# A change to a kernel

A Trainium2 kernel in raw Bass. Each change is traced through the code before it is run; then its result is given, and at the end why.

## The inputs

From the reference program:

~~~python
kernel_name = 'mk_vit_tower_postln_d1_tok_img256_r4_409163'
~~~

The reference program's inputs, by name, type and shape:

~~~text
x: float32 [8, 64, 128, 64]
L0_tok_W: float32 [64, 1152]
L0_ffn_router_w: float32 [8, 64]
L0_ffn_w1: float32 [8, 64, 64]
L0_ffn_b1: float32 [8, 64]
L0_ffn_w2: float32 [8, 64, 64]
L0_ffn_b2: float32 [8, 64]
~~~

## The kernel

This version passes the check below. Parts that the changes do not touch are left out, as marked.

~~~python
import math
from contextlib import ExitStack
import numpy as np
import concourse.bass as bass
from concourse import mybir
F32 = mybir.dt.float32
F16 = mybir.dt.float16
BF16 = mybir.dt.bfloat16
ALU = mybir.AluOpType
ACT = mybir.ActivationFunctionType
AX = mybir.AxisListType
B, C, T, V = 8, 64, 128, 64
PATCH, STRIDE = 16, 8
NP = (T + STRIDE - PATCH) // STRIDE + 1
NM = T // STRIDE
NF = 2 * (PATCH // 2 + 1)
FH = NF // 2
D = 64
E = 8
HALF = STRIDE // 2
BP = B // 2
NT = BP * NP
NTOK = 128 * NT
QC = 1024
NQ = NTOK // QC
PAIRS = NT // 2
BATCHES = ((0, 1), (1, 3), (3, 5), (5, 8))
BATCH_AT = (3, 12, 21)
BUSY_AHEAD, BUSY_BEHIND = 7, 6
LATE_SQUARES = {10: 6, 16: 7}
LATE_HIGHS = {5: 4, 13: 5, 25: 6, 34: 7}
LATE_NORMS = {12: 6, 18: 7}
NS = NQ * NT
NC = NQ * PAIRS
SLOT_BANK = (0, 2)
def slot_of(s):
    return s % 2
def sums_bank(q):
    return 4 + 2 * ((q + 1) % 2)
def sums_part_at(q):
    return 17 if q < NQ - 1 else 3
def batch_of(g):
    return [n for n, (a, b) in enumerate(BATCHES) if a <= g < b][0]
(SUM_HH, LEAST, INV_H, MINUS_MEAN, MEAN8, VAR_H, VAR_S, COV, SUM8, OF_H, OF_S, VAR_OUT, INV_OUT, KAPPA, SHARE, DEN,
 SUM_SS, SUM_HS, NORM, INV, ALPHA, ONE, TWO, VAR) = range(24)
ROWS = 24
NPAIR = E // 2
G = 8
NG = NT // G
TP = G // 2
HID = NPAIR * 128
BLK = TP * 128
PARTS = 3
STEPS = 12
PIECES = [(z, 0, TP) for z in range(NG - 1)] + [(NG - 1, 0, TP // 2), (NG - 1, TP // 2, TP)]
MASKS = 2 * PARTS
XR = 5
XLEN = (NM + 1) * HALF * V
X_SLOT = (0, 1, 2, 3, 4, 0, 1, 2)
X_TURN = (1, 1, 1, 1, 1, 2, 2, 2)
X_BEHIND = {5: 1, 6: 2, 7: 3}
SHARED_TAPS = [()] + 5 * [(0, 1, 2, 3)] + 2 * [(1, 2, 3)]
SHARED = [(b, s) for b in range(B) for s in SHARED_TAPS[b]]
ROW12 = 12 * 2 * V
SLOTS = 8
TAP_ORDER = (0, 2, 1, 3)
CONSTS = 128 + HALF * SLOTS + E + D + 1 + G + MASKS
HALVES = HID + 128
def constants():
    c = np.zeros((128, CONSTS + 128 + HALVES // 2), np.float32)
    c[:, 0:128] = np.eye(128)
    for half in range(2):
        rows = slice(64 * half, 64 * half + 64)
        for n, s in enumerate(TAP_ORDER):
            at = 128 + SLOTS * n
            for f in range(PATCH // 4):
                a = 2 * math.pi * f * (HALF * half + s) / PATCH
                c[rows, at + f] = math.cos(a) / math.sqrt(PATCH)
                c[rows, at + SLOTS // 2 + f] = -math.sin(a) / math.sqrt(PATCH)
            a = 2 * math.pi * (PATCH // 4) * (HALF * half + s) / PATCH
            c[rows, at + SLOTS // 2] = (-math.sin(a) if s % 2 else math.cos(a)) / math.sqrt(PATCH)
    at = 128 + HALF * SLOTS
    c[:, at:at + E] = np.arange(E) - E
    at += E
# ... lines 85 to 105 left out
def tower(nc, x, W, router_w, w1, b1, w2, b2, consts, out):
    ctx = ExitStack()
    with ctx:
        def sb(name, shape, dt):
            return ctx.enter_context(nc.sbuf_tensor(name, shape, dt))
        def sem(name):
            return ctx.enter_context(nc.semaphore(name))
# ... lines 113 to 124 left out
        sel, ident16 = sel_ident[:, 0:HID], sel_ident[:, HID:HALVES]
# ... lines 126 to 131 left out
        probs = ring[:, 0:8 * QC].rearrange("p (i q) -> p i q", i=8)
# ... lines 133 to 137 left out
        hilo, lohi = (big[:, i * NTOK // 2:(i + 1) * NTOK // 2].bitcast(F16) for i in range(2))
# ... lines 139 to 151 left out
        rowsum = sb("rowsum", [128, NQ * NT], F32)
# ... lines 153 to 155 left out
        w1s = sb("w1s", [128, HID], F32)
# ... lines 157 to 162 left out
        b1s = sb("b1s", [128, NPAIR], F32)
        def x_at(b):
            if X_SLOT[b] < 3:
                slot = ring[:, X_SLOT[b] * XLEN:(X_SLOT[b] + 1) * XLEN]
            else:
                slot = (both_f if X_SLOT[b] == 3 else big)[:, 0:XLEN]
            return slot.rearrange("p (m s v) -> p m s v", m=NM + 1, s=HALF)
        def x_beyond(i):
            return x_at(i)[:, NM, :, :]
        def x_around(b, s):
            even = x_at(b)[:, 0:NM:2, s, :]
            return bass.AP(even.tensor, even.offset, (even.ap[0], even.ap[1], even.ap[1][:1] + (2,), even.ap[2]))
        def differences(s):
            piece = (h[:, NT - 2 * G:NT, :].rearrange("p j o -> p (j o)"), sums[:, NTOK - 2048:NTOK - 1024], sums[:, NTOK - 1024:NTOK],
                     big[:, NTOK - 1024:NTOK])[s]
            return piece.rearrange("p (j e v) -> p j e v", j=NM // 2, e=2)
        hT = big[:, 0:NTOK // 2]
        comb = sb("comb", [128, 2, TP, 128], F16)
        combT = sb("combT", [128, 2, BLK], F16)
        late = ring[:, 0:15 * 512].rearrange("p (i t) -> p i t", t=512)
        hid, hidc = late[:, 0:4], late[:, 4:8]
# ... lines 184 to 187 left out
        ps = ctx.enter_context(nc.psum_tensor("ps", [128, 4096], F32))
        def bank(i, n=1):
            return ps[:, 512 * i:512 * (i + n)]
        def pieces_of(z):
            return [w for w, piece in enumerate(PIECES) if piece[0] == z]
        def result_bank(z, p):
            return bank(7) if z == NG - 1 and p >= TP // 2 else bank(4 + z % 2)
        def part_bank(x, b):
            return bank(sums_bank(x) + b) if x < NQ - 1 else bank(5 + b)
# ... lines 197 to 200 left out
        s_hilo = [sem(f"s_hilo{i}") for i in range(2)]
        s_lohi = [sem(f"s_lohi{i}") for i in range(2)]
# ... lines 203 to 206 left out
        s_prod, s_prodev, s_tr, s_h = (sem(n) for n in ("s_prod", "s_prodev", "s_tr", "s_h"))
        s_ss, s_rt, s_f, s_fhi, s_fs = (sem(n) for n in ("s_ss", "s_rt", "s_f", "s_fhi", "s_fs"))
        s_sc, s_pr, s_lo, s_straight, s_ph, s_pv, s_oev = (sem(n) for n in ("s_sc", "s_pr", "s_lo", "s_straight", "s_ph", "s_pv", "s_oev"))
# ... lines 210 to 219 left out
        def chained(eng, s, base=0):
            n = [0]
            def then(ins):
                n[0] += 1
                ins.then_inc(s, 1)
                eng.wait_ge(s, base + n[0])
            return then
# ... lines 227 to 229 left out
        def _(sp):
            sp.dma_start(wraw, W.rearrange("o (g c) -> o g c", c=C)).then_inc(s_wg, 16)
            def swapped(i):
                sp.wait_ge(s_hilo[i % 2], 16 * (i // 2 + 1))
                at = slice(1024 * i, 1024 * i + 1024)
                for rows in (0, 64):
                    sp.dma_start(lohi[64 - rows:128 - rows, at], hilo[rows:rows + 64, at]).then_inc(s_lohi[i % 2], 16)
            def transposed(i):
                sp.wait_ge(s_fs, i + 1)
                if i >= 1:
                    swapped(i - 1)
                if i >= 2:
                    sp.wait_ge(s_lohi[i % 2], 32 * (i // 2))
                sp.dma_start_transpose(hilo[:, 1024 * i:1024 * i + 1024].rearrange("p (j t) -> p j t", t=128),
                                       fs[:, G * i:G * i + G, :].rearrange("p j o -> p (j o)")).then_inc(s_hilo[i % 2], 16)
            for b in range(B):
                if b in X_BEHIND:
# ... lines 247 to 255 left out
            for half in range(2):
# ... lines 257 to 259 left out
                with nc.allow_non_contiguous_dma(reason="512 floats"):
                    sp.dma_start(routers[rows, E * half:E * half + E], router_w.rearrange("e d -> d e")).then_inc(s_w, 16)
                sp.dma_start(w2s[rows], w2[half:E:2].rearrange("i k o -> k i o")).then_inc(s_w1r, 16)
                with nc.allow_non_contiguous_dma(reason="512 floats"):
                    sp.dma_start(b1s[rows], b1[half:E:2].rearrange("i k -> k i")).then_inc(s_w1r, 16)
            for w, (g, p0, p1) in enumerate(PIECES):
                if g < NG - 1:
# ... lines 267 to 275 left out
        def _(pool):
# ... lines 277 to 290 left out
            def sl(n):
                return slice(n * G, n * G + G)
            def wide(v):
                return v.unsqueeze(2).to_broadcast([128, G, D])
            def inverse_norm(i):
                pool.wait_ge(s_ss, i + 1)
                pool_ts(stat[:, LEAST, sl(i)], stat[:, SUM_HH, sl(i)], 1e-24, None, ALU.max).then_inc(s_least, 1)
                pool.wait_ge(s_least, i + 1)
                gt(stat[:, INV_H, sl(i)], stat[:, LEAST, sl(i)], minus_half, ALU.pow).then_inc(s_rt, 1)
# ... lines 300 to 309 left out
            def scalars(n):
                a, b = BATCHES[n]
                t = slice(a * G, b * G)
                def row(i):
                    return stat[:, i, t]
# ... lines 315 to 332 left out
                then(gt(row(NORM), row(NORM), row(SUM_SS), ALU.add))
                pool_ts(row(NORM), row(NORM), 1e-24, None, ALU.max).then_inc(s_n2, 1)
                pool.wait_ge(s_n2, n + 1)
                gt(row(INV), row(NORM), halves, ALU.pow).then_inc(s_inv, 1)
# ... lines 337 to 364 left out
        def _(pe):
# ... lines 366 to 381 left out
            def u_bank(b):
                return bank(2 * (b % 2))
            def both_rows(b, s):
                x_b, out_b = x_at(b), u_bank(b)
                first, second = weff[:, s, 0:D], weff[:, s, D:2 * D]
                reach = NM // 2 - 1
                mm(out_b[0:64, :], first, x_b[:, 0:NM:2, s, :], start=(s == 0), stop=False, skip_group_check=True)
                mm(out_b[64:128, :], first, x_b[:, 1:NM:2, s, :], start=(s == 0), stop=False, skip_group_check=True)
                mm(out_b[0:64, :], second, x_b[:, 1:NM:2, s, :], start=False, stop=(s == HALF - 1), skip_group_check=True)
                return mm(out_b[64:128, 0:V * reach], second, x_b[:, 2:1 + 2 * reach:2, s, :], start=False,
                          stop=(s == HALF - 1), skip_group_check=True)
            def shared_row(b, s):
                pe.wait_ge(s_diff, SHARED.index((b, s)) + 1)
                x_b, out_b, d = x_at(b), u_bank(b), differences(s)
                first_one = s == SHARED_TAPS[b][0]
                for e in range(2):
                    last = mm(out_b[64 * e:64 * e + 64, :], weff[:, s, D * e:D * e + D], d[:, :, e, :],
                              start=(s == 0), stop=(s == HALF - 1), skip_group_check=True)
                last.then_inc(s_taken, 1)
                for e in range(2):
                    last = mm(bank(2 * (b % 2) + 1)[64 * e:64 * e + 64, 0:256], wboth[:, s, :], x_b[:, 1 + 2 * e:NM:4, s, :],
                              start=first_one, stop=(s == HALF - 1), skip_group_check=True)
                return last
            def loaded(b):
                pe.wait_ge(s_xb[X_SLOT[b]], 16 * X_TURN[b])
                pe.wait_ge(s_xc[X_SLOT[b]], 16 * X_TURN[b])
            def kept_busy(n):
                for i in range(n):
                    mm(bank(7)[:, 0:256], zeros[:, 0:128], zeros, start=True, stop=True)
            def edge(b):
                return mm(u_bank(b)[64:128, V * (NM // 2 - 1):V * NM // 2], wedge[:, :], x_at(b)[:, NM - 1, HALF - 1, :],
                          start=False, stop=True, skip_group_check=True)
            def first_products():
                loaded(0)
                for n, s in enumerate(TAP_ORDER):
                    if n % 2 == 0:
                        pe.wait_ge(s_weff, n // 2 + 1)
                    if n == 3:
                        pe.wait_ge(s_wpad, 1)
                        mm(bank(7)[64:128, 0:D], both_halves, wpad[:, :], start=True, stop=True).then_inc(s_shift, 1)
                    both_rows(0, s)
                pe.wait_ge(s_clear, 3)
                pe.wait_ge(s_wedge, 1)
                edge(0).then_inc(s_prod, 1)
            def products(b):
                loaded(b)
                if b >= 2:
                    pe.wait_ge(s_prodev, b - 1)
                if b == 1:
                    pe.wait_ge(s_wboth, 1)
                for s in range(HALF):
                    if s in SHARED_TAPS[b]:
                        shared_row(b, s)
                    else:
                        both_rows(b, s)
                edge(b).then_inc(s_prod, 1)
            def tokens(i):
                bp, n0 = i // 2, 8 * (i % 2)
                pe.wait_ge(s_prodev, 2 * bp + 2)
                if i == 1:
                    pe.wait_ge(s_b2o, 1)
                if i >= 2:
                    pe.wait_ge(s_h, i - 1)
                for j in range(n0 // 2, n0 // 2 + 4):
                    for r in range(2):
                        rows = slice(64 * r, 64 * r + 64)
                        last = mm(bank(4 + i % 2 * 2 + r)[:, 64 * (j - n0 // 2):64 * (j - n0 // 2) + 64],
                                  prod[rows, bp, j, :, :].rearrange("p c v -> p (c v)"),
                                  ident[rows, rows], is_transpose=True, start=True, stop=True)
                for k in range(n0 // 4, n0 // 4 + 2):
                    for r in range(2):
                        rows = slice(64 * r, 64 * r + 64)
                        last = mm(bank(4 + i % 2 * 2 + r)[:, 256 + 64 * (k - n0 // 4):320 + 64 * (k - n0 // 4)],
                                  prod[rows, bp, NM // 2 + k, :, :].rearrange("p c v -> p (c v)"),
                                  ident[rows, rows], is_transpose=True, start=True, stop=True)
                last.then_inc(s_tr, 1)
            zeros = x_beyond(0).rearrange("p s v -> p (s v)")
            pe.wait_ge(s_clear, 1)
            kept_busy(BUSY_AHEAD)
            transposed_pairs()
            kept_busy(BUSY_BEHIND)
            first_products()
            products(1)
            pe.wait_ge(s_b2r, 32)
            mm(b2_rows, to_rows[:, :], b2raw[:, :], start=True, stop=True).then_inc(s_b2c, 1)
            for b in range(2, B):
                products(b)
                if b % 2 == 0:
                    tokens(b - 2)
                    tokens(b - 1)
            highs = (hilo[0:64, :], lohi[64:128, :])
            lows = (lohi[0:64, :], hilo[64:128, :])
            def scores(s):
                k, q0 = s % NT, s // NT * QC
                if s >= 2:
                    pe.wait_ge(s_pr, s - 1)
                for of_k, of_q in ((highs, highs), (highs, lows), (lows, highs)):
                    for m in (0, 64):
                        for r in range(2):
                            last = mm(bank(SLOT_BANK[slot_of(s)] + r)[m:m + 64, :],
                                      of_k[r][:, 128 * k + m:128 * k + m + 64],
                                      of_q[r][:, q0 + 512 * r:q0 + 512 * r + 512],
                                      start=(of_k is highs and of_q is highs), stop=(of_k is lows),
                                      skip_group_check=True)
                last.then_inc(s_sc, 1)
            def high_sums(g, crossed):
                pe.wait_ge(s_pr, 4 * g + 4)
                q = 2 * g // PAIRS
                if g % (PAIRS // 2) == 0 and q >= 2 and not crossed:
                    pe.wait_ge(s_spc, 2 * q - 2)
                    pe.wait_ge(s_cr, 2 * q - 2)
                for s in range(4 * g, 4 * g + 4):
                    for m in (0, 64):
                        for r in range(2):
                            half = 1 - r if crossed else r
                            last = mm(bank(sums_bank(s // NT) + half)[m:m + 64, :], fs[64 * r:64 * r + 64, s % NT, m:m + 64],
                                      probs[64 * r:64 * r + 64, s % 8, :].bitcast(BF16)[:, 1024 * half + 1:
                                                                                       1024 * half + 1024:2],
                                      start=(s % NT == 0 and not crossed), stop=False, skip_group_check=True)
                last.then_inc(s_ph if crossed else s_straight, 1)
            def low_sums(g, crossed):
                pe.wait_ge(s_lo, 4 * g + 4)
                for c in (2 * g, 2 * g + 1):
                    for e in range(2):
                        s = 2 * c + e
                        for r in range(2):
                            half = 1 - r if crossed else r
                            last = mm(bank(sums_bank(s // NT) + half)[64 * e:64 * e + 64, :], fs[64 * r:64 * r + 64, s % NT, 0:64],
                                      probs_lo[64 * r:64 * r + 64, s % 8, 512 * half:512 * half + 512],
                                      start=False, stop=(s % NT >= NT - 2), skip_group_check=True)
                if not crossed:
                    last.then_inc(s_pv, 1)
            def sums_tokens(x, b):
                if b == 0:
                    pe.wait_ge(s_oev, x + 1)
                if x == NQ - 1:
                    pe.wait_ge(s_cev, 1)
                for k in range(4):
                    for m in (0, 64):
                        t = 128 * (G * x + 4 * b + k) + m
                        last = mm(part_bank(x, b)[m:m + 64, (D + 1) * k:(D + 1) * (k + 1)], outT[:, t:t + 64], centred_both,
                                  start=True, stop=True)
                last.then_inc(s_at, 1)
            def token_transposes(y):
# ... lines 526 to 531 left out
                if y >= 3:
                    pe.wait_ge(s_cev, y - 1)
                    for p in range(TP):
                        for r in range(2):
                            rows = slice(64 * r, 64 * r + 64)
                            last = mm(bank(6 + r)[:, 64 * p:64 * p + 64],
                                      h[rows, G * y + 2 * p:G * y + 2 * p + 2, :].rearrange("p j o -> p (j o)"),
                                      ident[rows, rows], is_transpose=True, start=True, stop=True)
                for p in range(TP if y < 3 else 0):
                    last = mm(bank(7)[:, 128 * p:128 * p + 128],
                              h[:, G * y + 2 * p:G * y + 2 * p + 2, :].rearrange("p j o -> p (j o)"), ident,
                              is_transpose=True, start=True, stop=True)
                last.then_inc(s_htr, 1)
            def router_logits(y):
                pe.wait_ge(s_w, 64)
                pe.wait_ge(s_htev, y + 1)
                for p in range(TP):
                    for m in range(2):
                        t = BLK * y + 128 * p + 64 * m
                        last = mm(bank(7)[64 * m:64 * m + 64, 2 * E * p:2 * E * p + 2 * E], hT[:, t:t + 64],
                                  routers[:, :], start=True, stop=True)
                last.then_inc(s_lg, 1)
            def combine_transposes(y):
                pe.wait_ge(s_comb, y + 1)
                if y == 0:
                    pe.wait_ge(s_sel, 16)
                if y >= 1:
                    pe.wait_ge(s_cev, y)
                if y >= 2:
                    pe.wait_ge(s_htev, min(y + 2, NG))
                if y == 1:
                    pe.wait_ge(s_spc, 2 * NQ)
                    pe.wait_ge(s_cr, 2 * NQ)
                for p in range(TP):
                    for m in range(2):
                        last = mm(bank(6).bitcast(F16)[64 * m:64 * m + 64, 128 * p:128 * p + 128],
                                  comb[:, y % 2, p, 64 * m:64 * m + 64], ident16[:, :], is_transpose=True, start=True, stop=True)
                last.then_inc(s_ctr, 1)
            def up(u):
                y, i = u // NPAIR, u % NPAIR
                if u >= 1:
                    pe.wait_ge(s_gelu, 2 * u)
                for m in (0, 64):
                    for r in range(2):
                        rows = slice(64 * r, 64 * r + 64)
                        last = mm(bank(r)[m:m + 64, :], w1s[rows, 128 * i + m:128 * i + m + 64], hT[rows, BLK * y:BLK * y + BLK],
                                  start=True, stop=True)
                last.then_inc(s_up, 1)
            def expand(u):
                y, i = u // NPAIR, u % NPAIR
                pe.wait_ge(s_cev, y + 1)
                if u >= 1:
                    pe.wait_ge(s_hw, 2 * u)
                for m in (0, 64):
                    for r in range(2):
                        rows = slice(64 * r, 64 * r + 64)
                        last = mm(bank(2 + r)[m:m + 64, :], sel[rows, 128 * i + m:128 * i + m + 64], combT[rows, y % 2, :],
                                  start=True, stop=True)
                last.then_inc(s_ex, 1)
            def beside(q, t):
                at = t - sums_part_at(q)
                if at == 0:
                    sums_tokens(q - 1, 0)
                    sums_tokens(q - 1, 1)
                if q == NQ - 1:
                    if t == 19:
                        token_transposes(0)
                    if t == 21:
                        router_logits(0)
                    if t == 30:
                        token_transposes(1)
                    if t == PAIRS - 1:
                        combine_transposes(0)
                        pe.wait_ge(s_pr, NQ * NT - 1)
                        up(0)
            pe.wait_ge(s_hilo[0], 16)
            pe.wait_ge(s_lohi[0], 32)
            pe.wait_ge(s_prodev, B - 1)
            scores(0)
            tokens(B - 2)
            tokens(B - 1)
            pe.wait_ge(s_prodev, B)
            for c in range(NC + 3):
                t = c % PAIRS
                crossed = c % 2 == 1
                of_high, of_low = c // 2 - 1, c // 2 - 1 if crossed else c // 2 - 2
                if c == NC + 1:
                    pe.wait_ge(s_pr, NS)
                    expand(0)
                if PAIRS < c <= NC:
                    beside((c - 1) // PAIRS, (c - 1) % PAIRS)
                if 0 < c < PAIRS and t % 4 == 0:
                    i = t // 4
                    pe.wait_ge(s_hilo[i % 2], 16 * (i // 2 + 1))
                    pe.wait_ge(s_lohi[i % 2], 32 * (i // 2 + 1))
                if 0 < c < NC:
                    scores(2 * c)
                if c < NC:
                    scores(2 * c + 1)
                if crossed and c >= 3:
                    pe.wait_ge(s_straight, c // 2)
                elif c >= 4:
                    pe.wait_ge(s_ph, c // 2 - 1)
                if c == 2:
                    pe.wait_ge(s_h, NG)
                if of_low >= 0:
                    low_sums(of_low, crossed)
                if 0 <= of_high < NC // 2:
                    high_sums(of_high, crossed)
            pe.wait_ge(s_w2c, 1)
            pe.wait_ge(s_b2, 1)
            def down(u):
                y, i = u // NPAIR, u % NPAIR
                if u == 0:
                    pe.wait_ge(s_oev, NQ)
                if u == NPAIR:
# ... lines 648 to 651 left out
                if i == 0 and y == NG - 1:
                    pe.wait_ge(s_centred, NG)
                pe.wait_ge(s_hw, 2 * u + 2)
                def tile(p, r, m):
                    return result_bank(y, p)[m:m + 64, D * (2 * p + r):D * (2 * p + r) + D]
                if i == 0:
                    firsts = (0, TP // 2) if y == NG - 1 else (0,)
                    for p in range(TP):
                        for r in range(2):
                            for m in (0, 64):
                                mm(tile(p, r, m), combT[:, y % 2, 128 * p + m:128 * p + m + 64], b2s[:, r, :],
                                   start=(p in firsts and r == 0), stop=False, skip_group_check=True)
                for p in range(TP):
                    for r in range(2):
                        for m in (0, 64):
                            last = mm(tile(p, r, m), hidc[:, (2 * u + r) % 4, 128 * p + m:128 * p + m + 64], w2s[:, i, :],
                                      start=False, stop=(i == NPAIR - 1), skip_group_check=True)
                    if u == NPAIR * NG - 1 and p == TP // 2 - 1:
                        last.then_inc(s_y, 1)
# ... lines 671 to 691 left out
        def _(act):
            a = nc.scalar.activation
            act.dma_start(cst[:, :], consts[:, 0:CONSTS]).then_inc(s_cst, 16)
            def load(b):
                act.dma_start(x_at(b)[64:128, 0:NM].rearrange("p m s v -> p m (s v)"),
                              x_h[b, 1]).then_inc(s_xc[X_SLOT[b]], 16)
# ... lines 698 to 701 left out
            def h_squares(i):
                act.wait_ge(s_h, i + 1)
                if i >= 2:
                    act.wait_ge(s_ss, i - 1)
                a(squares[:, i % 2], h[:, G * i:G * i + G, :], ACT.Square).then_inc(s_sqf, 1)
            def odd_out(i):
                act.wait_ge(s_tr, i + 1)
                if i >= 2:
                    act.wait_ge(s_h, i - 1)
                of_rows = bank(4 + i % 2 * 2, 2).rearrange("p (r k o) -> p r k o", r=2, o=D)[:, :, 4:6, :]
                a(odd_part[i % 2].rearrange("p (k r) o -> p r k o", r=2), of_rows, ACT.Copy).then_inc(s_odd, 1)
            def f_of_h(i):
                act.wait_ge(s_rt, i + 1)
                act.wait_ge(s_h, i + 1)
                for j in range(G * i, G * i + G):
                    last = a(f[:, j, :], h[:, j, :], ACT.Copy, scale=stat[:, INV_H, j:j + 1])
                last.then_inc(s_f, 1)
            def high_of_f(i):
                act.wait_ge(s_f, i + 1)
                a(fs[:, G * i:G * i + G, 0:D], f[:, G * i:G * i + G, :], ACT.Copy).then_inc(s_fhi, 1)
            for b in range(B):
                act.wait_ge(s_prod, b + 1)
                used = 12 if b >= 1 else 8
                a(prod[:, b // 2, 0:used, b % 2, :], bank(2 * (b % 2), 2)[:, 0:V * used].rearrange("p (k v) -> p k v", v=V),
                  ACT.Copy).then_inc(s_prodev, 1)
                if b < 4:
                    load(b + 4)
                if b == 0:
                    act.wait_ge(s_clear, 2 + XR)
                    a(prod[:, 0, 8:12, 0, :], x_beyond(XR - 1), ACT.Copy)
                if b == 1:
                    act.wait_ge(s_b2c, 1)
                    a(b2f[:, 0, :], b2_rows, ACT.Copy).then_inc(s_b2o, 1)
                if b == 2:
                    odd_out(0)
                    odd_out(1)
                    h_squares(0)
                    h_squares(1)
                if b in (4, 6):
                    odd_out(b - 2)
# ... lines 742 to 748 left out
            def sl(n):
                return slice(n * G, n * G + G)
            def centred_squared(i):
                act.wait_ge(s_hc, i + 1)
                if i >= 1:
                    act.wait_ge(s_vh, i)
                a(sq_h, h[:, sl(i), :], ACT.Square).then_inc(s_hcsq, 1)
            def part(x, b):
                return part_bank(x, b)[:, 0:4 * (D + 1)].rearrange("p (k o) -> p k o", o=D + 1)[:, :, 0:D]
            def sums_copied(x, b):
                act.wait_ge(s_at, 2 * x + b + 1)
                if x == 0 and b == 0:
                    act.wait_ge(s_fs, NG)
                a(f[:, G * x + 4 * b:G * x + 4 * b + 4, :], part(x, b), ACT.Copy).then_inc(s_spc, 1)
            def sums_squared(x, b):
                if x == 0 and b == 0:
                    act.wait_ge(s_ss, NG)
                if x >= 1:
                    act.wait_ge(s_vs, x)
                act.wait_ge(s_spc, 2 * x + b + 1)
                t = slice(G * x + 4 * b, G * x + 4 * b + 4)
                a(sq_s[:, 4 * b:4 * b + 4, :], f[:, t, :], ACT.Square).then_inc(s_spq, 1)
            def sums_scaled(y, j0, j1):
                if j0 == 0:
                    act.wait_ge(s_ab, batch_of(y) + 1)
                    act.wait_ge(s_spc, 2 * y + 2)
                    act.wait_ge(s_cov, y + 1)
                for j in range(G * y + j0, G * y + j1):
                    last = a(f[:, j, :], f[:, j, :], ACT.Copy, scale=stat[:, OF_S, j:j + 1])
                if j1 == G:
                    last.then_inc(s_of_s, 1)
            def transposed_out(y):
                act.wait_ge(s_htr, y + 1)
                if y < 3:
                    a(hT[:, BLK * y:BLK * y + BLK], bank(7), ACT.Copy).then_inc(s_htev, 1)
                else:
                    a(hT[:, BLK * y:BLK * y + BLK].rearrange("p (k r t) -> p k r t", k=TP, r=2),
                      bank(6, 2).rearrange("p (r k t) -> p k r t", r=2, t=64)[:, 0:TP], ACT.Copy).then_inc(s_htev, 1)
            def gap_tanh(q):
                act.wait_ge(s_gap, q + 1)
                if q >= 1:
                    act.wait_ge(s_route, STEPS * q)
                a(rsmall[:, 3, :], rsmall[:, 2, :], ACT.Tanh, scale=0.5)
                a(rsmall[:, 5, :], rsmall[:, 2, :], ACT.Tanh, scale=-0.5).then_inc(s_tanh, 1)
            def combine_out(g):
                act.wait_ge(s_ctr, g + 1)
                if g >= 2:
                    act.wait_ge(s_dn, 4 * (g - 1))
                a(combT[:, g % 2, :], bank(6).bitcast(F16)[:, 0:BLK], ACT.Copy).then_inc(s_cev, 1)
            def out_squares(w):
                z, p0, p1 = PIECES[w]
                act.wait_ge(s_z, w + 1)
                a(sq_o[:, 2 * p0:2 * p1, :], h[:, G * z + 2 * p0:G * z + 2 * p1, :], ACT.Square).then_inc(s_osq, 1)
            def gelu(u, r):
                act.wait_ge(s_up, u + 1)
                if u >= 2:
                    act.wait_ge(s_hw, 2 * u + r - 3)
                a(hid[:, (2 * u + r) % 4, :], bank(r), ACT.Gelu, bias=b1s[:, u % 4:u % 4 + 1]).then_inc(s_gelu, 1)
            def beside(q, t):
                if q <= NG // 2:
                    if t in (6, 13):
                        centred_squared(2 * q - 2 + t // 13)
                at = t - sums_part_at(q)
                if at in (1, 4):
                    sums_copied(q - 1, at // 4)
                if at in (2, 5):
                    sums_squared(q - 1, at // 4)
                if q == NQ - 1:
                    if 14 <= t <= 17:
                        sums_scaled(0, 2 * t - 28, 2 * t - 26)
                    if t == 20:
                        transposed_out(0)
                    if 24 <= t <= 27:
                        sums_scaled(1, 2 * t - 48, 2 * t - 46)
                    if t == 25:
                        gap_tanh(0)
                    if t == PAIRS - 1:
                        a(rsmall[:, 7, 0:1], ident[:, 0:1], ACT.Gelu)
                        combine_out(0)
            for s in range(NS):
                q, k = s // NT, s % NT
                if s in LATE_SQUARES:
                    h_squares(LATE_SQUARES[s])
                if s == 1:
                    odd_out(NG - 2)
                    odd_out(NG - 1)
                if s in LATE_HIGHS:
                    high_of_f(LATE_HIGHS[s])
                act.wait_ge(s_sc, s + 1)
                if s >= 8:
                    act.wait_ge(s_ph, s // 4 - 1)
                    act.wait_ge(s_lo, s - 7)
                a(probs[:, s % 8, :], bank(SLOT_BANK[slot_of(s)], 2), ACT.Exp,
                  accum_out=rowsum[:, s:s + 1]).then_inc(s_pr, 1)
                if q >= 1 and k % 2:
                    beside(q, k // 2)
            act.wait_ge(s_w1r, 64)
            act.wait_ge(s_ph, NC // 2 - 1)
            act.wait_ge(s_lo, NS - 4)
            for g in range(NG + 1):
                for i in range(NPAIR):
                    u, y, q, z = NPAIR * g + i, g + 2, g + 1, g - 1
                    if u < NPAIR * NG:
                        gelu(u, 0)
                        gelu(u, 1)
                    if u == 0:
                        transposed_out(1)
                    if g == 0 and i in (1, 2):
                        sums_copied(NQ - 1, i - 1)
                        sums_squared(NQ - 1, i - 1)
                    if i < 2 and y < NG:
                        sums_scaled(y, 4 * i, 4 * i + 4)
# ... lines 861 to 873 left out
        def _(dve):
            tt, ts, cp, red = nc.vector.tensor_tensor, nc.vector.tensor_scalar, nc.vector.tensor_copy, nc.vector.tensor_reduce
            stt = nc.vector.scalar_tensor_tensor
            def wide(v, n, d=D):
                return v.unsqueeze(2).to_broadcast([128, n, d])
# ... lines 879 to 884 left out
            def folded(ins, n):
                ins.then_inc(s_fold, 1)
                dve.wait_ge(s_fold, n)
            dve.wait_ge(s_wfold, 1)
            pairs = ps[:, 2048:2048 + SLOTS * 128].rearrange("p (j e o) -> p e j o", e=2, o=D)
            for q in range(2):
                w, v, u = wtaps[q], wsum[q], wpar[q]
                folded(tt(w, pairs[:, q].unsqueeze(1).to_broadcast([128, 2, SLOTS, D]),
                          factors[:, 2 * q:2 * q + 2, :].unsqueeze(3).to_broadcast([128, 2, SLOTS, D]), ALU.mult), 3 * q + 1)
                folded(tt(v, w[:, :, 0:4], w[:, :, 4:8], ALU.add), 3 * q + 2)
                folded(tt(u, v[:, :, 0:2], v[:, :, 2:4], ALU.add), 3 * q + 3)
                tt(weff[:, q:HALF:2, 0:D], u[:, :, 0], u[:, :, 1], ALU.add)
                tt(weff[:, q:HALF:2, D:2 * D], u[:, :, 0], u[:, :, 1], ALU.subtract).then_inc(s_weff, 1)
            dve.wait_ge(s_weff, 2)
            red(wpad[:, :], weff[:, :, D:2 * D].rearrange("p s k -> p k s"), AX.X, ALU.add).then_inc(s_wpad, 1)
            tt(wboth[:, :, :], weff[:, :, 0:D], weff[:, :, D:2 * D], ALU.add).then_inc(s_wboth, 1)
            dve.wait_ge(s_shift, 1)
            cp(wedge[64:128, :], bank(7)[64:128, 0:D]).then_inc(s_wedge, 1)
            dve.wait_ge(s_clear, 2 + XR)
            then = chained(dve, s_ch[0])
            def differences_of(b, s):
                if s == SHARED_TAPS[b][0]:
                    dve.wait_ge(s_xb[X_SLOT[b]], 16 * X_TURN[b])
                    dve.wait_ge(s_xc[X_SLOT[b]], 16 * X_TURN[b])
                if (b - 1, s) in SHARED:
                    dve.wait_ge(s_taken, SHARED.index((b - 1, s)) + 1)
                odd = x_at(b)[:, 1:NM:2, s, :].unsqueeze(2).to_broadcast([128, NM // 2, 2, V])
                tt(differences(s), x_around(b, s), odd, ALU.subtract).then_inc(s_diff, 1)
            def tokens_out(i):
                dve.wait_ge(s_tr, i + 1)
                own = bank(4 + i % 2 * 2, 2).rearrange("p (r j o) -> p j r o", r=2, o=D)[:, 0:4]
                to = h[:, 8 * i:8 * i + 8, :].rearrange("p (j r) o -> p j r o", r=2)
                dve.wait_ge(s_odd, i + 1)
                tt(to, own, odd_part[i % 2].unsqueeze(2).to_broadcast([128, 4, 2, D]), ALU.add).then_inc(s_h, 1)
            def norms(i):
                sl = slice(G * i, G * i + G)
                dve.wait_ge(s_sqf, i + 1)
                red(stat[:, SUM_HH, sl], squares[:, i % 2], AX.X, ALU.add).then_inc(s_ss, 1)
# ... lines 923 to 943 left out
            def low_part(s):
                dve.wait_ge(s_pr, s + 1)
                if s >= 8:
                    dve.wait_ge(s_pv, s // 4 - 1)
                tt(probs_lo[:, s % 8, :], probs[:, s % 8, :], probs[:, s % 8, :].bitcast(BF16)[:, 1:2 * QC:2],
                   ALU.subtract).then_inc(s_lo, 1)
            def sums_out(q):
                dve.wait_ge(s_pv, (q + 1) * PAIRS // 2)
                cp(outT[:, q * QC:q * QC + QC], bank(sums_bank(q), 2)).then_inc(s_oev, 1)
            then = chained(dve, s_ch[1])
            def sl(n):
                return slice(n * G, n * G + G)
            def mean(i):
                if i == 0:
                    dve.wait_ge(s_f, NG)
                then(red(stat[:, SUM8, sl(i)], h[:, sl(i), :], AX.X, ALU.add))
                ts(stat[:, MEAN8, sl(i)], stat[:, SUM8, sl(i)], 8.0 / D, None, ALU.mult)
                ts(stat[:, MINUS_MEAN, sl(i)], stat[:, SUM8, sl(i)], -1.0 / D, None, ALU.mult).then_inc(s_mean, 1)
            def centred(i):
                dve.wait_ge(s_mean, i + 1)
                tt(h[:, sl(i), :], h[:, sl(i), :], wide(stat[:, MINUS_MEAN, sl(i)], G), ALU.add).then_inc(s_hc, 1)
            def token_variance(i):
                dve.wait_ge(s_hcsq, i + 1)
                red(stat[:, VAR_H, sl(i)], sq_h, AX.X, ALU.add).then_inc(s_vh, 1)
            def sums_crossed(x, b):
                t = slice(G * x + 4 * b, G * x + 4 * b + 4)
                dve.wait_ge(s_spc, 2 * x + b + 1)
                dve.wait_ge(s_hc, x + 1)
                if x >= 1:
                    dve.wait_ge(s_cov, x)
                part = part_bank(x, b)[:, 0:4 * (D + 1)].rearrange("p (k o) -> p k o", o=D + 1)
                cp(stat[:, SUM8, t].unsqueeze(2), part[:, :, D:D + 1])
                tt(by_s[:, 4 * b:4 * b + 4, :], h[:, t, :], f[:, t, :], ALU.mult).then_inc(s_cr, 1)
            def sums_variance(x):
                dve.wait_ge(s_spq, 2 * x + 2)
                red(stat[:, VAR_S, sl(x)], sq_s, AX.X, ALU.add).then_inc(s_vs, 1)
            def covariance(x):
                dve.wait_ge(s_cr, 2 * x + 2)
                red(stat[:, COV, sl(x)], by_s, AX.X, ALU.add).then_inc(s_cov, 1)
            def denominators(n):
                t = slice(BATCHES[n][0] * G, BATCHES[n][1] * G)
                then(red(stat[:, DEN, t], rowsum[:, :].rearrange("p (q k) -> p k q", q=NQ)[:, t, :], AX.X, ALU.add))
                nc.vector.reciprocal(stat[:, DEN, t], stat[:, DEN, t]).then_inc(s_den, 1)
            def scaled(y):
                dve.wait_ge(s_ab, batch_of(y) + 1)
                tt(h[:, sl(y), :], h[:, sl(y), :], wide(stat[:, OF_H, sl(y)], G), ALU.mult).then_inc(s_scaled, 1)
            def normed(y):
                dve.wait_ge(s_scaled, y + 1)
                dve.wait_ge(s_of_s, y + 1)
                tt(h[:, sl(y), :], h[:, sl(y), :], f[:, sl(y), :], ALU.add).then_inc(s_ln, 1)
            def w2_centred():
                dve.wait_ge(s_w1r, 64)
                then(red(rsmall[:, 5, 0:NPAIR], w2s[:, :, :], AX.X, ALU.add))
                then(ts(rsmall[:, 6, 0:NPAIR], rsmall[:, 5, 0:NPAIR], -1.0 / D, None, ALU.mult))
                tt(w2s[:, :, :], w2s[:, :, :], wide(rsmall[:, 6, 0:NPAIR], NPAIR), ALU.add).then_inc(s_w2c, 1)
            def b2_step(k):
                if k == 0:
# ... lines 1001 to 1020 left out
            def final_variance(w):
                z, p0, p1 = PIECES[w]
                t = slice(G * z + 2 * p0, G * z + 2 * p1)
                dve.wait_ge(s_osq, w + 1)
                red(stat[:, VAR_OUT, t], sq_o[:, 2 * p0:2 * p1, :], AX.X, ALU.add).then_inc(s_var2, 1)
            def last_scaled(w):
                z, p0, p1 = PIECES[w]
                t = slice(G * z + 2 * p0, G * z + 2 * p1)
                dve.wait_ge(s_istd2, NG)
                tt(h[:, t, :], h[:, t, :], wide(stat[:, INV_OUT, t], 2 * (p1 - p0)), ALU.mult).then_inc(s_last, 1)
            def by_tile(v):
                return v.rearrange("p (t e) -> p t e", e=E)
            def R(i):
                return by_tile(rtmp[:, i, :])
            def of_tile(i):
                return wide(rsmall[:, i, :], G, E)
            numbers = enum.unsqueeze(1).to_broadcast([128, G, E])
            NEEDS = {1: 0, 2: 1, 3: 2, 4: 3, 5: 4, 6: 5, 7: 6, 8: 7, 9: 2, 10: 9, 11: 10, 12: 11}
            def logits_out(y):
                dve.wait_ge(s_lg, y + 1)
                logits = by_tile(bank(7)[:, 0:G * E])
                then(red(rsmall[:, 0, :], logits, AX.X, ALU.max))
                tt(R(0), logits, of_tile(0), ALU.subtract).then_inc(s_centred, 1)
            def route(y, step):
                copies = combine[:, y % 2, :, 0:2 * E * PARTS].rearrange("p j (c e) -> p j c e", e=2 * E)
                high, low = copies[:, :, :, 0:E], copies[:, :, :, E:2 * E]
                if step in NEEDS:
                    dve.wait_ge(s_route, STEPS * y + NEEDS[step] + 1)
                else:
                    dve.wait_ge(s_centred, y + 1)
                if step == 0:
# ... lines 1052 to 1054 left out
                if step == 2:
                    tt(R(3), numbers, of_tile(1), ALU.is_equal).then_inc(s_route, 1)
                if step == 3:
                    stt(R(4), R(3), -1e30, R(0), ALU.mult, ALU.add).then_inc(s_route, 1)
                if step == 4:
                    red(rsmall[:, 2, :], R(4), AX.X, ALU.max).then_inc(s_gap, 1)
                    dve.wait_ge(s_gap, y + 1)
                    tt(R(5), R(4), of_tile(2), ALU.is_equal).then_inc(s_route, 1)
                if step == 5:
                    tt(R(6), R(5), numbers, ALU.mult).then_inc(s_route, 1)
                if step == 6:
                    red(rsmall[:, 4, :], R(6), AX.X, ALU.min).then_inc(s_route, 1)
                if step == 7:
                    tt(R(7), numbers, of_tile(4), ALU.is_equal).then_inc(s_route, 1)
                if step == 8:
                    dve.wait_ge(s_tanh, y + 1)
                    stt(R(8), of_tile(3), 1.0, R(7), ALU.add, ALU.mult).then_inc(s_route, 1)
                if step == 9:
                    stt(R(9), of_tile(5), 1.0, R(3), ALU.add, ALU.mult).then_inc(s_route, 1)
                if step == 10:
                    tt(R(11), R(8), R(9), ALU.add).then_inc(s_route, 1)
                if step == 11:
                    if y >= 2:
                        dve.wait_ge(s_ctr, y - 1)
                    cp(high, R(11).unsqueeze(2).to_broadcast([128, G, PARTS, E])).then_inc(s_route, 1)
                if step == 12:
                    tt(low, R(11).unsqueeze(2).to_broadcast([128, G, PARTS, E]), high, ALU.subtract).then_inc(s_comb, 1)
            def weigh(u, r):
                dve.wait_ge(s_gelu, 2 * u + r + 1)
                dve.wait_ge(s_ex, u + 1)
                if u >= 2:
                    dve.wait_ge(s_dn, u - 1)
                i = (2 * u + r) % 4
                tt(hidc[:, i, :], hid[:, i, :], bank(2 + r), ALU.mult).then_inc(s_hw, 1)
            def result_added(w):
                z, p0, p1 = PIECES[w]
                t = slice(G * z + 2 * p0, G * z + 2 * p1)
                if w == NG - 1:
                    dve.wait_ge(s_y, 1)
                else:
                    dve.wait_ge(s_dn, NPAIR * z + NPAIR)
                stt(h[:, t, :], h[:, t, :], 2.0, result_bank(z, p0)[:, 128 * p0:128 * p1].rearrange("p (j o) -> p j o", o=D),
                    ALU.mult, ALU.add).then_inc(s_z, 1)
            EARLY_STEPS = {22: (0,), 23: (1, 2), 24: (3, 4), 25: (5,), 26: (6, 7), 27: (8, 9, 10), 28: (11,), 29: (12,)}
            STEPS_OF = ((0, 1, 2, 3), (4, 5, 6), (7, 8, 9, 10, 11, 12), ())
            def beside(q, t):
                if q <= NG // 2:
                    i = 2 * q - 2 + t // 10
                    if t in (3, 10):
                        mean(i)
                    if t in (5, 12):
                        centred(i)
                    if t in (8, 15):
                        token_variance(i)
                at = t - sums_part_at(q)
                if at in (1, 4):
                    sums_crossed(q - 1, at // 4)
                if at == 7:
                    sums_variance(q - 1)
                if at == 8:
                    covariance(q - 1)
                if q == NG // 2 + 1 and t == 14:
                    w2_centred()
                if q == NG // 2 + 2 and t < 14:
                    b2_step(t)
                if q == NQ - 1:
                    if t in BATCH_AT:
                        denominators(BATCH_AT.index(t))
                    if t == 14:
                        scaled(0)
                    if t == 18:
                        normed(0)
                    if t == 25:
                        scaled(1)
                    if t == 28:
                        normed(1)
                    if t == 22:
                        logits_out(0)
                    for step in EARLY_STEPS.get(t, ()):
                        route(0, step)
            for s in range(NS):
                q, k = s // NT, s % NT
                if s in LATE_NORMS:
                    norms(LATE_NORMS[s])
# ... lines 1139 to 1182 left out
_INS = ["x", "L0_tok_W", "L0_ffn_router_w", "L0_ffn_w1", "L0_ffn_b1", "L0_ffn_w2", "L0_ffn_b2"]
def kernel(**inputs):
# ... lines 1185 to 1190 left out
    for name in _INS:
        a = _np.ascontiguousarray(inputs[name])
        arrays[f"in_{name}_dram"] = a
        args.append(nc.dram_tensor(f"in_{name}_dram", a.shape, _mybir.dt.from_np(a.dtype), kind="ExternalInput").ap())
    c = constants()
    arrays["consts_dram"] = c
    args.append(nc.dram_tensor("consts_dram", c.shape, _mybir.dt.from_np(c.dtype), kind="ExternalInput").ap())
    args.append(nc.dram_tensor("out_dram", (B, V * NP, D), _mybir.dt.float32, kind="ExternalOutput").ap())
# ... lines 1199 to 1202 left out
~~~

## The check

Each version is built for the chip and then run in the instruction-level simulator with its race detector on. The run must end, and the outputs must be finite and agree with the reference within bounds. A version can fail by a data race, a semaphore race, a deadlock, NaN or inf, wrong values, a read of memory that it has not written, or a refusal by the build. The simulator fills memory that was never written with NaN and refuses most reads of bytes that still belong to an earlier tile.

## Change 1, to the kernel above

~~~diff
--- before.py
+++ after.py
@@ -34,7 +34,7 @@
 NC = NQ * PAIRS
 SLOT_BANK = (0, 2)
 def slot_of(s):
-    return s % 2
+    return (s + 1) % 2 if s else 0
 def sums_bank(q):
     return 4 + 2 * ((q + 1) % 2)
 def sums_part_at(q):
@@ -430,6 +430,11 @@
                 if b == 1:
                     pe.wait_ge(s_wboth, 1)
                 for s in range(HALF):
+                    if b == B - 1 and s == HALF - 1:
+                        pe.wait_ge(s_hilo[0], 16)
+                        pe.wait_ge(s_lohi[0], 32)
+                        pe.wait_ge(s_prodev, B - 1)
+                        scores(0)
                     if s in SHARED_TAPS[b]:
                         shared_row(b, s)
                     else:
@@ -455,6 +460,21 @@
                                   prod[rows, bp, NM // 2 + k, :, :].rearrange("p c v -> p (c v)"),
                                   ident[rows, rows], is_transpose=True, start=True, stop=True)
                 last.then_inc(s_tr, 1)
+            highs = (hilo[0:64, :], lohi[64:128, :])
+            lows = (lohi[0:64, :], hilo[64:128, :])
+            def scores(s):
+                k, q0 = s % NT, s // NT * QC
+                if s == 1 or s >= 3:
+                    pe.wait_ge(s_pr, max(s - 1, 1))
+                for of_k, of_q in ((highs, highs), (highs, lows), (lows, highs)):
+                    for m in (0, 64):
+                        for r in range(2):
+                            last = mm(bank(SLOT_BANK[slot_of(s)] + r)[m:m + 64, :],
+                                      of_k[r][:, 128 * k + m:128 * k + m + 64],
+                                      of_q[r][:, q0 + 512 * r:q0 + 512 * r + 512],
+                                      start=(of_k is highs and of_q is highs), stop=(of_k is lows),
+                                      skip_group_check=True)
+                last.then_inc(s_sc, 1)
             zeros = x_beyond(0).rearrange("p s v -> p (s v)")
             pe.wait_ge(s_clear, 1)
             kept_busy(BUSY_AHEAD)
@@ -469,21 +489,6 @@
                 if b % 2 == 0:
                     tokens(b - 2)
                     tokens(b - 1)
-            highs = (hilo[0:64, :], lohi[64:128, :])
-            lows = (lohi[0:64, :], hilo[64:128, :])
-            def scores(s):
-                k, q0 = s % NT, s // NT * QC
-                if s >= 2:
-                    pe.wait_ge(s_pr, s - 1)
-                for of_k, of_q in ((highs, highs), (highs, lows), (lows, highs)):
-                    for m in (0, 64):
-                        for r in range(2):
-                            last = mm(bank(SLOT_BANK[slot_of(s)] + r)[m:m + 64, :],
-                                      of_k[r][:, 128 * k + m:128 * k + m + 64],
-                                      of_q[r][:, q0 + 512 * r:q0 + 512 * r + 512],
-                                      start=(of_k is highs and of_q is highs), stop=(of_k is lows),
-                                      skip_group_check=True)
-                last.then_inc(s_sc, 1)
             def high_sums(g, crossed):
                 pe.wait_ge(s_pr, 4 * g + 4)
                 q = 2 * g // PAIRS
@@ -574,7 +579,7 @@
                 for m in (0, 64):
                     for r in range(2):
                         rows = slice(64 * r, 64 * r + 64)
-                        last = mm(bank(r)[m:m + 64, :], w1s[rows, 128 * i + m:128 * i + m + 64], hT[rows, BLK * y:BLK * y + BLK],
+                        last = mm(bank(2 + r)[m:m + 64, :], w1s[rows, 128 * i + m:128 * i + m + 64], hT[rows, BLK * y:BLK * y + BLK],
                                   start=True, stop=True)
                 last.then_inc(s_up, 1)
             def expand(u):
@@ -585,7 +590,7 @@
                 for m in (0, 64):
                     for r in range(2):
                         rows = slice(64 * r, 64 * r + 64)
-                        last = mm(bank(2 + r)[m:m + 64, :], sel[rows, 128 * i + m:128 * i + m + 64], combT[rows, y % 2, :],
+                        last = mm(bank(r)[m:m + 64, :], sel[rows, 128 * i + m:128 * i + m + 64], combT[rows, y % 2, :],
                                   start=True, stop=True)
                 last.then_inc(s_ex, 1)
             def beside(q, t):
@@ -604,10 +609,7 @@
                         combine_transposes(0)
                         pe.wait_ge(s_pr, NQ * NT - 1)
                         up(0)
-            pe.wait_ge(s_hilo[0], 16)
-            pe.wait_ge(s_lohi[0], 32)
-            pe.wait_ge(s_prodev, B - 1)
-            scores(0)
+            scores(1)
             tokens(B - 2)
             tokens(B - 1)
             pe.wait_ge(s_prodev, B)
@@ -626,7 +628,7 @@
                     pe.wait_ge(s_lohi[i % 2], 32 * (i // 2 + 1))
                 if 0 < c < NC:
                     scores(2 * c)
-                if c < NC:
+                if 0 < c < NC:
                     scores(2 * c + 1)
                 if crossed and c >= 3:
                     pe.wait_ge(s_straight, c // 2)
@@ -719,7 +721,16 @@
             def high_of_f(i):
                 act.wait_ge(s_f, i + 1)
                 a(fs[:, G * i:G * i + G, 0:D], f[:, G * i:G * i + G, :], ACT.Copy).then_inc(s_fhi, 1)
+            def exponential(s):
+                act.wait_ge(s_sc, s + 1)
+                if s >= 8:
+                    act.wait_ge(s_ph, s // 4 - 1)
+                    act.wait_ge(s_lo, s - 7)
+                a(probs[:, s % 8, :], bank(SLOT_BANK[slot_of(s)], 2), ACT.Exp,
+                  accum_out=rowsum[:, s:s + 1]).then_inc(s_pr, 1)
             for b in range(B):
+                if b == B - 1:
+                    exponential(0)
                 act.wait_ge(s_prod, b + 1)
                 used = 12 if b >= 1 else 8
                 a(prod[:, b // 2, 0:used, b % 2, :], bank(2 * (b % 2), 2)[:, 0:V * used].rearrange("p (k v) -> p k v", v=V),
@@ -803,7 +814,7 @@
                 act.wait_ge(s_up, u + 1)
                 if u >= 2:
                     act.wait_ge(s_hw, 2 * u + r - 3)
-                a(hid[:, (2 * u + r) % 4, :], bank(r), ACT.Gelu, bias=b1s[:, u % 4:u % 4 + 1]).then_inc(s_gelu, 1)
+                a(hid[:, (2 * u + r) % 4, :], bank(2 + r), ACT.Gelu, bias=b1s[:, u % 4:u % 4 + 1]).then_inc(s_gelu, 1)
             def beside(q, t):
                 if q <= NG // 2:
                     if t in (6, 13):
@@ -829,17 +840,13 @@
                 q, k = s // NT, s % NT
                 if s in LATE_SQUARES:
                     h_squares(LATE_SQUARES[s])
-                if s == 1:
+                if s == 2:
                     odd_out(NG - 2)
                     odd_out(NG - 1)
                 if s in LATE_HIGHS:
                     high_of_f(LATE_HIGHS[s])
-                act.wait_ge(s_sc, s + 1)
-                if s >= 8:
-                    act.wait_ge(s_ph, s // 4 - 1)
-                    act.wait_ge(s_lo, s - 7)
-                a(probs[:, s % 8, :], bank(SLOT_BANK[slot_of(s)], 2), ACT.Exp,
-                  accum_out=rowsum[:, s:s + 1]).then_inc(s_pr, 1)
+                if s >= 1:
+                    exponential(s)
                 if q >= 1 and k % 2:
                     beside(q, k // 2)
             act.wait_ge(s_w1r, 64)
@@ -1085,7 +1092,7 @@
                 if u >= 2:
                     dve.wait_ge(s_dn, u - 1)
                 i = (2 * u + r) % 4
-                tt(hidc[:, i, :], hid[:, i, :], bank(2 + r), ALU.mult).then_inc(s_hw, 1)
+                tt(hidc[:, i, :], hid[:, i, :], bank(r), ALU.mult).then_inc(s_hw, 1)
             def result_added(w):
                 z, p0, p1 = PIECES[w]
                 t = slice(G * z + 2 * p0, G * z + 2 * p1)
~~~

### Trace

1. The hunks in order.
 - `slot_of`: the score slot sequence changes (banks 0,1 or 2,3).
 - `products`: before tap 3 of b = 7, three waits and `scores(0)` are inserted (s_hilo[0], s_lohi[0], s_prodev, banks 0,1).
 - `highs`, `lows` and `scores` move up; the s_pr wait inside becomes `if s == 1 or s >= 3`, value `max(s - 1, 1)`.
 - `up` moves from banks 0,1 to 2,3, and `expand` from 2,3 to 0,1.
 - The PE preamble becomes `scores(1)`, `tokens(6)`, `tokens(7)`; trip c = 0 issues no scores.
 - ACT: `exponential` is a function; exponential 0 moves ahead of the b = 7 evacuation; `odd_out(6)` and `odd_out(7)` move from s = 1 to s = 2; the main loop skips s = 0.
 - `gelu` reads banks 2,3 and `weigh` reads banks 0,1.

2. Constants: NP = 16, NT = 64, NQ = 8, NS = 512, PAIRS = 32, NC = 256, NTOK = 8192, NG = 8. Slots by `(s + 1) % 2 if s else 0`: s = 0 gives 0, s = 1 gives 0, 2 gives 1, 3 gives 0, 4 gives 1, 510 gives 1, 511 gives 0. Scores 0 and 1 share banks 0,1. PE and ACT both use the same function.

3. Can a score overwrite an unread bank? Score 1 waits s_pr >= 1, so exponential 0 is complete. Score 2 has no s_pr wait. It writes banks 2,3, last used by product 7, and `pe.wait_ge(s_prodev, B)` stands before the c loop. Score 3 waits s_pr >= 2, so exponential 1 has read banks 0,1. Score 4 waits for 3, so exponential 2 has read banks 2,3. In the middle, score 100 (slot 1) waits for 99, covering exponential 98 on slot 1. Score 511 waits for 510, covering 509 on slot 0. Every reuse is covered.

4. Does `scores(0)` inside `products(7)` meet a live bank? `u_bank(7)` is bank 2, and the shared taps use bank 3. Score 0 uses banks 0,1, which held product 6; `pe.wait_ge(s_prodev, B - 1)` = 7 means ACT has evacuated b = 6. The open groups in banks 2,3 keep their has_written bits, since the Trainium skill's PSUM page limits a first matmul's clear to its own bank and quadrants. Tap 3 then accumulates correctly. Exponential 0 reads banks 0,1 while tap 3 writes 2,3, so no bank collision arises.

5. Are the operands of score 0 ready? It reads columns 0:128 and 0:1024 of hilo and lohi, group 0 only. The waits are 16 and 32, the values formerly used. `differences(3)` is `big[:, 7168:8192]`, which lies in lohi's half at f16 columns 6144:8192, groups 6 and 7, so it does not meet group 0. x_at(4), also in `big`, was consumed by product 4.

6. Can those waits now deadlock? lohi group 0 comes from `swapped(0)`, called in `transposed(1)` after s_fs >= 2. So the ACT and DVE work for groups 0 and 1 must precede anything blocked on product 7. Tokens 0 and 1 were issued at b = 2, and ACT's `h_squares(0)` and `(1)` are at b = 2. The ACT lines 742 to 748 and DVE lines 923 to 943, with the calls of `f_of_h`, `high_of_f` and the low half, are left out. If groups 0 and 1 were reached only in ACT's trip b = 7, a cycle would form. LATE_HIGHS begins at group 4, so four groups are handled in the b loop; nothing printed puts the first two in the last trip. No cycle is shown.

7. ACT against PE around b = 7. ACT finishes b = 6, then waits s_sc >= 1. PE has s_prodev = 7 and issues score 0, then tap 3, edge, s_prod = 8, then score 1, which waits s_pr = 1. ACT runs exponential 0, then its wait on s_prod >= 8 is met and prodev becomes 8. Neither side waits on the other's later work. `if b == B - 1` precedes the s_prod wait.

8. Memory written by exponential 0: probs slot 0 is `ring[:, 0:1024]`. XLEN = 17*4*64 = 4352, so slot 0 of ring is 0:4352 (x 5), slot 1 is 4352:8704 (x 6), slot 2 is 8704:13056 (x 7). x 5 is finished: ACT has seen s_prod >= 7, and the DVE differences of x 5 fed those matmuls. x 7, still read by tap 3, lies beyond 8704, and all of `probs` ends at 8192. No overlap.

9. Low part of score 0: formerly s_pr >= 1 implied product 7 was done; now it does not. Where does `probs_lo` lie? Its definition is left out. One slot is 1024 two-byte values, or 512 fp32 columns. Even if it followed probs at ring column 8192, slot 0 would end at 8704, exactly where x 7 starts. Slot 1 needs s_pr >= 2, hence score 1, which PE issues after all of product 7; matmuls complete in program order. The printed lines show no overlap.

10. Moved `odd_out` calls. ACT order is now exp 0, evacuate 7, exp 1, odd_out 6, odd_out 7, exp 2. Exponential 1 needs s_sc >= 2 only. PE then does token 6 (s_prodev 8, s_h >= 5) and token 7 (s_h >= 6), giving s_tr 7 and 8. At c = 1 score 2 is free and score 3 waits s_pr >= 2, already available. At c = 2 score 4 waits for 3, after odd_out 7, whose input tokens are already issued. `s_h >= NG` precedes the first high sums in banks 6,7. DVE's tokens_out 6 and 7 need s_odd 7 and 8, which ACT gives before exponential 2; exponentials below 8 have no DVE wait of their own. No cycle.

11. Does exponential 1 now overtake reads it used to follow? It used to wait, through odd_out 7, for tokens 6 and 7 to be transposed. It writes `ring[:, 1024:2048]`. Those tokens read `prod`, whose placement is left out; the printed view does not put it in ring. PSUM reads of tokens are in banks 4 to 7, away from banks 0,1.

12. Count of scores: 0 in products, 1 in the preamble, then 2c and 2c+1 for c = 1 to 255, ending at 511. s_sc reaches 512, in order; exponentials 0 to 511 each occur once. The q = 0 trips call no `beside`, so skipping s = 0 loses nothing.

13. Tail: `up(0)` waits s_pr >= 511, so exponential 510 has freed banks 2,3, its new target. Banks 0,1 hold score 511. `expand(0)` waits s_pr >= 512 before writing banks 0,1. `gelu` reads `bank(2 + r)` and `weigh` reads `bank(r)`, matching. Up u waits s_gelu 2u, expand u waits s_hw 2u. With the old mapping up in 0,1 would have collided with score 511, so the swap is consistent. Results use banks 4, 5 and 7, sums of the last part 5 and 6.

14. Names: `scores`, `highs` and `lows` are bound before `products(7)` is called; `exponential` before the ACT loop. No operand changes kind or size, and no space is added.

15. Weighing: slot reuse, counts and the tail all close. The riskiest access is score 0 and its exponential inside product 7, closed by `pe.wait_ge(s_prodev, B - 1)` and by the ring offsets. The residual risk is the left-out placing of group 0 and 1 work, which could only show as a deadlock. The forecast is a pass.

Verdict before the run: it passes the check (chance of passing: 84 in 100).

### Result

The version passed the check. It also gave the right result on a Trainium2 chip.

## Why change 1 passed

A near version failed with a data race:

~~~text
PsumBankConflict: PSUM bank conflict (core 0): PE WRITE(ps) and the earlier Activation READ(ps) both use PSUM bank 0, partitions 0-31, and nothing orders them: the earlier instruction is Activation instruction #643 and engine PE is only synchronized with Activation instructions through #642.
Prior Instruction I-18133 : ACT Activation wait:S[s_lo]>=504 out=[dt.float32@ring_set+7168:[[13056, 128], [1, 1024]], dt.float32@rowsum_set+511:[[512, 128], [1, 1]]] in=[dt.float32@ps_set:[[4096, 128], [1, 1024]], 0, 1, 0] func=ActivationFunctionType.Exp  update:S[s_pr]++1
[cut]
~~~

From that version to this one:

~~~diff
--- before.py
+++ after.py
@@ -580,5 +580,5 @@
                     for r in range(2):
                         rows = slice(64 * r, 64 * r + 64)
-                        last = mm(bank(r)[m:m + 64, :], w1s[rows, 128 * i + m:128 * i + m + 64], hT[rows, BLK * y:BLK * y + BLK],
+                        last = mm(bank(2 + r)[m:m + 64, :], w1s[rows, 128 * i + m:128 * i + m + 64], hT[rows, BLK * y:BLK * y + BLK],
                                   start=True, stop=True)
                 last.then_inc(s_up, 1)
@@ -591,5 +591,5 @@
                     for r in range(2):
                         rows = slice(64 * r, 64 * r + 64)
-                        last = mm(bank(2 + r)[m:m + 64, :], sel[rows, 128 * i + m:128 * i + m + 64], combT[rows, y % 2, :],
+                        last = mm(bank(r)[m:m + 64, :], sel[rows, 128 * i + m:128 * i + m + 64], combT[rows, y % 2, :],
                                   start=True, stop=True)
                 last.then_inc(s_ex, 1)
@@ -815,5 +815,5 @@
                 if u >= 2:
                     act.wait_ge(s_hw, 2 * u + r - 3)
-                a(hid[:, (2 * u + r) % 4, :], bank(r), ACT.Gelu, bias=b1s[:, u % 4:u % 4 + 1]).then_inc(s_gelu, 1)
+                a(hid[:, (2 * u + r) % 4, :], bank(2 + r), ACT.Gelu, bias=b1s[:, u % 4:u % 4 + 1]).then_inc(s_gelu, 1)
             def beside(q, t):
                 if q <= NG // 2:
@@ -1093,5 +1093,5 @@
                     dve.wait_ge(s_dn, u - 1)
                 i = (2 * u + r) % 4
-                tt(hidc[:, i, :], hid[:, i, :], bank(2 + r), ALU.mult).then_inc(s_hw, 1)
+                tt(hidc[:, i, :], hid[:, i, :], bank(r), ALU.mult).then_inc(s_hw, 1)
             def result_added(w):
                 z, p0, p1 = PIECES[w]
~~~

The swap of the last score banks is the fragile place. NS = 512, and `return (s + 1) % 2 if s else 0` puts score 510 in slot 1 (banks 2,3) and score 511 in slot 0 (banks 0,1). `up(0)` is issued at c = 256, after score 511, behind only `pe.wait_ge(s_pr, NQ * NT - 1)`, which is 511. That covers exponentials 0 to 510, so only banks 2,3 are free. `up` writes `bank(2 + r)`. `expand(0)`, which writes `bank(r)`, comes after `pe.wait_ge(s_pr, NS)`, 512. `gelu` and `weigh` read the matching banks.

The near version kept `up` on `bank(r)`. Its message names an Activation read with `rowsum_set+511`, wait `s_lo>=504` (511 - 7) and `ring_set+7168` (slot 7 of probs): exponential 511. PE is synchronized only through the instruction before it. The PE writer is not named; it is likely `up(0)`, first to write bank 0 after score 511. In the kernel before the change, score 511 was in banks 2,3, so the same wait of 511 protected `bank(r)`.

The rule is in the message and in the Trainium skill's PSUM page: two engines on one bank and quadrant need an ordering.

The trace in hindsight. Step 13 decided it: `up(0)` waits for 511, which frees banks 2,3 and leaves score 511 in banks 0,1, and it named the collision of the old mapping that the near run shows. Step 2 supplied the slots. 

Step 6 rested on the left-out placement of groups 0 and 1 in the ACT and DVE loops; the pass settles that no deadlock arises. Step 9 guessed the place and element size of `probs_lo`, and step 11 left the place of `prod` open; the simulator reported no race in either, and the chip run gave the right result.

To carry over. When a change shifts the parity of a two-slot PSUM rotation, recompute the slot of the last items and check that each later user of those banks waits for the exponential that read its own bank, especially where a wait stops one short of the total.
